# A change to a kernel

A Trainium2 kernel in Tile for eight cores. Each change is traced through the code before it is run; then its result is given, and at the end why.

## The inputs

From the reference program:

~~~python
kernel_name = 'mk_perceiver_d1_seqx_r2_3732ef'
~~~

The reference program's inputs, by name, type and shape, before any split over the cores:

~~~text
x: bfloat16 [64, 32, 512]
ctx_512: bfloat16 [64, 257, 256]
L0_xattn_Wq: bfloat16 [512, 512]
L0_xattn_Wkv: bfloat16 [1024, 256]
L0_xattn_Wo: bfloat16 [512, 512]
L0_attn_wq: bfloat16 [512, 512]
L0_attn_w_down: bfloat16 [512, 256]
L0_attn_wk_up: bfloat16 [256, 512]
L0_attn_wv_up: bfloat16 [256, 512]
L0_attn_wo: bfloat16 [512, 512]
L0_ffn_Wr: bfloat16 [512, 8]
L0_ffn_W1: bfloat16 [8, 512, 768]
L0_ffn_W2: bfloat16 [8, 768, 512]
L0_ffn_W3: bfloat16 [8, 512, 768]
~~~

## The kernel

This version passes the check below.

~~~python
import math
from contextlib import ExitStack
import ml_dtypes
import numpy as np
from concourse import mybir
from concourse.kernels.custom_comms.mesh import tile_mesh_allgather_device
BF = mybir.dt.bfloat16
F32 = mybir.dt.float32
ALU = mybir.AluOpType
ACT = mybir.ActivationFunctionType
AX = mybir.AxisListType
ALL = ("core_a", "core_b", "hbm")
NB, NQ, D, C, S, H, HD = 8, 32, 512, 256, 257, 16, 32
E, HID, CAP = 8, 768, 112
REST = 256 - CAP
NPRE = 3
NMID = 3
EPS = 1e-5
def input_shard_spec():
    return {"x": (ALL, None, None), "ctx_512": (ALL, None, None)}
def _consts():
    p = np.arange(128)
    ident = np.eye(128)
    tri = (p[:, None] <= p[None, :]).astype(np.float32)
    ones = np.ones((128, 128))
    iota = np.broadcast_to(1 + np.arange(256)[None, :], (128, 256))
    cb = np.concatenate([ident, tri, ones, iota], axis=1).astype(ml_dtypes.bfloat16)
    inv = (1.0 / 10000.0 ** (np.arange(0, HD, 2, dtype=np.float32) / HD)).astype(np.float32)
    ang = np.outer(np.arange(NQ, dtype=np.float32), inv)
    cos, sin = np.cos(ang), np.sin(ang)
    d = p % HD
    ct = cos[:, d // 2].T
    st = sin[:, d // 2].T * np.where(d % 2 == 0, -1.0, 1.0)[:, None]
    sc = 1.0 / math.sqrt(HD)
    bm = np.zeros((128, 4))
    bm[:4, :4] = np.eye(4)
    cf = np.concatenate([ct * sc, st * sc, ct, st, bm, np.full((128, 1), -0.5)], axis=1).astype(np.float32)
    return cb, cf
def kernel(tc, ins, outs):
    nc = tc.nc
    pe, act, dve, pool = nc.tensor, nc.scalar, nc.vector, nc.gpsimd
    out = outs[0]
    cb_np, cf_np = _consts()
    cb_d = nc.inline_tensor(cb_np, name="constb")
    cf_d = nc.inline_tensor(cf_np, name="constf")
    x_d = ins["x"].rearrange("b q d -> (b q) d").rearrange("(t p) d -> p t d", p=128)
    ctx_f = ins["ctx_512"].rearrange("b s c -> (b s) c")
    with ExitStack() as st:
        cst = st.enter_context(tc.sbuf_pool(name="cst", bufs=1))
        wp = st.enter_context(tc.sbuf_pool(name="wp", bufs=NPRE))
        stb = st.enter_context(ExitStack())
        bt = stb.enter_context(tc.sbuf_pool(name="bt", bufs=1))
        wk = stb.enter_context(tc.sbuf_pool(name="wk", bufs=2))
        sta = st.enter_context(ExitStack())
        at = sta.enter_context(tc.sbuf_pool(name="at", bufs=1, side="right"))
        wka = sta.enter_context(tc.sbuf_pool(name="wka", bufs=3, side="right"))
        wpt = sta.enter_context(tc.sbuf_pool(name="wpt", bufs=4, side="right"))
        psx = st.enter_context(tc.psum_pool(name="psx", bufs=1))
        ps = st.enter_context(tc.psum_pool(name="ps", bufs=2))
        ps2 = st.enter_context(tc.psum_pool(name="ps2", bufs=2))
        def bank(dt=F32):
            return ps.tile([128, 512 if dt == F32 else 1024], dt, name="bank", tag="bank")
        def bank2():
            return ps2.tile([128, 2, 512], F32, name="bank2", tag="bank2")
        X = [psx.tile([128, D], F32, name=f"X{t}") for t in range(2)]
        x_sb = cst.tile([128, 2, D], BF, name="x_sb")
        nc.sync.dma_start(out=x_sb[:], in_=x_d)
        cb = cst.tile([128, 640], BF, name="cb")
        nc.scalar.dma_start(out=cb[:], in_=cb_d[:, :])
        cf = cst.tile([128, 133], F32, name="cf")
        nc.scalar.dma_start(out=cf[:], in_=cf_d[:, :])
        WqT = at.tile([128, 4, D], BF, name="WqT")
        nc.sync.dma_start_transpose(out=WqT[:], in_=ins["L0_xattn_Wq"][:, :])
        Wk = at.tile([128, 4, C], BF, name="Wk")
        nc.scalar.dma_start(
            out=Wk[:], in_=ins["L0_xattn_Wkv"][0:D, :].rearrange("(g p) c -> p g c", p=128)
        )
        ctxT = at.tile([128, 2, 2064], BF, name="ctxT")
        WvT = at.tile([128, 2, D], BF, name="WvT")
        for k in range(2):
            nc.sync.dma_start_transpose(
                out=ctxT[:, :, k * 1024 : (k + 1) * 1024], in_=ctx_f[k * 1024 : (k + 1) * 1024, :]
            )
            if k == 0:
                nc.sync.dma_start_transpose(out=WvT[:], in_=ins["L0_xattn_Wkv"][D : 2 * D, :])
        ctxE = at.tile([8, C], BF, name="ctxE")
        nc.sync.dma_start(out=ctxE[:], in_=ctx_f[2048:2056, :])
        WoT = bt.tile([128, 4, D], BF, name="WoT")
        nc.sync.dma_start_transpose(out=WoT[:], in_=ins["L0_xattn_Wo"][:, :])
        def wload(nm, rows, cols):
            t = bt.tile([128, rows // 128, cols], BF, name="w_" + nm)
            nc.sync.dma_start(out=t[:], in_=ins[nm].rearrange("(k p) n -> p k n", p=128))
            return t
        wq = wload("L0_attn_wq", D, D)
        wku = wload("L0_attn_wk_up", C, D)
        wd = wload("L0_attn_w_down", D, C)
        wvu = wload("L0_attn_wv_up", C, D)
        wo = wload("L0_attn_wo", D, D)
        Wr = wload("L0_ffn_Wr", D, E)
        def wexp(e, wp):
            w1 = wp.tile([128, 4, HID], BF, name="w1")
            nc.sync.dma_start(out=w1[:], in_=ins["L0_ffn_W1"][e].rearrange("(k p) n -> p k n", p=128))
            w3 = wp.tile([128, 4, HID], BF, name="w3")
            nc.sync.dma_start(out=w3[:], in_=ins["L0_ffn_W3"][e].rearrange("(k p) n -> p k n", p=128))
            w2 = wp.tile([128, 6, D], BF, name="w2")
            nc.sync.dma_start(out=w2[:], in_=ins["L0_ffn_W2"][e].rearrange("(k p) n -> p k n", p=128))
            return w1, w3, w2
        wexps = {}
        for e in range(NPRE):
            wexps[e] = wexp(e, wp)
        ident = cb[:, 0:128]
        tri = cb[:, 128:256]
        ones = cb[:, 256:384]
        iota = cb[:, 384:640]
        cq, sq = cf[:, 0:32], cf[:, 32:64]
        csk = cf[:, 64:128].rearrange("p (a q) -> p a q", a=2)
        bmask = cf[0:4, 128:132]
        mhalf = cst.tile([128, 1], F32, name="mhalf")
        st.enter_context(
            tc.manual_schedule(
                engines={
                    mybir.EngineType.PE, mybir.EngineType.Activation,
                    mybir.EngineType.DVE, mybir.EngineType.Pool,
                }
            )
        )
        hz = cst.tile([128, 512], BF, name="hz")
        dve.memset(hz[:], 0.0)
        pool.memset(mhalf[:], -0.5)
        wact = cst.tile([1, 8], BF, name="wact")
        act.activation(out=wact[:], in_=hz[0:1, 0:8], func=ACT.Exp)
        def hot(n, where=None):
            for _ in range(n):
                pw_ = bank() if where is None else where
                pe.matmul(pw_[:], lhsT=hz[:, 0:128], rhs=hz[:], start=True, stop=True)
        hot(13, X[1])
        def ln_stats(src, k):
            stt = k.tile([128, 6], F32, name="ln_st")
            dve.bn_stats(out=stt[:], in_=src)
            mv = k.tile([128, 2], F32, name="ln_mv")
            dve.bn_aggr(out=mv[:], in_=stt[:])
            rs = k.tile([128, 1], F32, name="ln_rs")
            ve = k.tile([128, 1], F32, name="ln_ve")
            dve.tensor_scalar(out=ve[:], in0=mv[:, 1:2], scalar1=EPS, scalar2=None, op0=ALU.add)
            pool.tensor_tensor(out=rs[:], in0=ve[:], in1=mhalf[:], op=ALU.pow)
            return mv, rs
        def ln_apply(src, dst, mv, rs):
            dve.tensor_scalar(
                out=dst, in0=src, scalar1=mv[:, 0:1], scalar2=rs[:], op0=ALU.subtract, op1=ALU.mult
            )
        def transpose4(src):
            pt = bank(BF)
            for c in range(4):
                pe.transpose(pt[:, c * 128 : (c + 1) * 128], src[:, c * 128 : (c + 1) * 128], ident)
            return pt
        ctxL = ctxT[:, :, 0:2056].rearrange("p c (b s) -> p c b s", b=NB)
        Vl = at.tile([128, 2, D], BF, name="Vl")
        PLm = at.tile([128, H, 4, NQ], BF, name="PLm")
        QtT = at.tile([128, 2, 2, 16, 4, NQ], BF, name="QtT")
        OT = at.tile([128, 4, 256], BF, name="OT")
        Vx = at.tile([128, NB, 2, D], BF, name="Vx")
        PLt = [at.tile([128, 4, 4], BF, name=f"PL{t}") for t in range(2)]
        Ps, sms, dgs, PTs = {}, {}, {}, {}
        xnT, QT = {}, {}
        def q_ln(t):
            mv, rs = ln_stats(x_sb[:, t, :], wka)
            xn = wka.tile([128, D], BF, name="xnq", bufs=2)
            ln_apply(x_sb[:, t, :], xn[:], mv, rs)
            pt = transpose4(xn)
            xnT[t] = wka.tile([128, 4, 128], BF, name="xnT", bufs=2)
            act.copy(out=xnT[t][:], in_=pt[:, 0:512].rearrange("p (c t) -> p c t", c=4))
        def q_proj(t):
            pq = bank()
            for g in range(4):
                for k in range(4):
                    pe.matmul(
                        pq[:, g * 128 : (g + 1) * 128], lhsT=WqT[:, k, g * 128 : (g + 1) * 128],
                        rhs=xnT[t][:, k, :], start=(k == 0), stop=(k == 3),
                    )
            QT[t] = wka.tile([128, 4, 128], BF, name="QT", bufs=2)
            p4 = pq[:].rearrange("p (g t) -> p g t", g=4)
            act.activation(out=QT[t][:], in_=p4, func=ACT.Copy, scale=1.0 / math.sqrt(HD))
        def q_fold(t, gp, rows):
            tl = {}
            if len(rows) == 4:
                b2 = bank2()
                tl[0], tl[1] = b2[:, 0, :], b2[:, 1, :]
            for i in rows:
                if i not in tl:
                    tl[i] = bank()[:]
            for gg in range(2):
                g = 2 * gp + gg
                for cc in range(2):
                    for i in rows:
                        pe.matmul(
                            tl[i][:, (2 * cc + gg) * 128 : (2 * cc + gg + 1) * 128],
                            lhsT=Wk[32 * i : 32 * i + 32, g, cc * 128 : (cc + 1) * 128],
                            rhs=QT[t][32 * i : 32 * i + 32, g, :],
                            start=True, stop=True, tile_position=(32 * i, 0),
                        )
            for i in rows:
                o = QtT[:, t, :, 8 * gp : 8 * gp + 8, i, :]
                src = tl[i].rearrange("p (c n q) -> p c n q", c=2, q=NQ)
                if i % 2 == 0:
                    dve.tensor_copy(out=o, in_=src)
                else:
                    act.copy(out=o, in_=src)
        def q_fold_steps():
            for gp in range(2):
                for ip in range(2):
                    q_fold(1, gp, (2 * ip, 2 * ip + 1))
                    yield
        wqs = bt.tile([128, 4, D], BF, name="wqs")
        wkus = bt.tile([128, 2, D], BF, name="wkus")
        def swap_weights():
            for dst, src, nk in ((wqs, wq, 4), (wkus, wku, 2)):
                s4 = src[:].rearrange("p k (n two) -> p k n two", two=2)
                d4 = dst[:].rearrange("p k (n two) -> p k n two", two=2)
                for k in range(nk):
                    for a in range(2):
                        pool.tensor_copy(out=d4[:, k, :, a], in_=s4[:, k, :, 1 - a])
                    yield
        def last_keys():
            pt = bank(BF)
            for cc in range(2):
                pe.transpose(pt[:, cc * 8 : cc * 8 + 8], ctxE[:, cc * 128 : (cc + 1) * 128], cb[0:8, 0:8])
            dve.tensor_copy(
                out=ctxT[:, :, 2048:2056], in_=pt[:, 0:16].rearrange("p (c k) -> p c k", c=2)
            )
        def last_vals(t):
            pv = bank()
            for cc in range(2):
                pe.matmul(
                    pv[0:4, :], lhsT=ctxL[:, cc, 4 * t : 4 * t + 4, 256], rhs=WvT[:, cc, :],
                    start=(cc == 0), stop=(cc == 1),
                )
            act.copy(out=Vl[0:4, t, :], in_=pv[0:4, :])
        scs = {}
        def a_sc(b, gp):
            if gp == 0:
                Ps[b] = wka.tile([128, 4, S], BF, name="P")
                sms[b] = wka.tile([128, 8], F32, name="sm")
            sc = bank2()
            scs[b, gp] = sc
            for gg in range(2):
                g = 2 * gp + gg
                for cc in range(2):
                    pe.matmul(
                        sc[:, gg, 0:S], lhsT=QtT[:, b // 4, cc, 4 * g + b % 4, :, :],
                        rhs=ctxT[:, cc, b * S : (b + 1) * S], start=(cc == 0), stop=(cc == 1),
                    )
        def a_exp(b, gp):
            sc, sm = scs.pop((b, gp)), sms[b]
            dve.tensor_reduce(
                out=sm[:, 4 + 2 * gp : 6 + 2 * gp], in_=sc[:, :, 0:S], axis=AX.X, op=ALU.max, negate=True
            )
            for gg in range(2):
                g = 2 * gp + gg
                act.activation(
                    out=Ps[b][:, g, :], in_=sc[:, gg, 0:S], func=ACT.Exp,
                    bias=sm[:, 4 + g : 5 + g], accum_out=sm[:, g : g + 1],
                )
        def a_norm(b):
            rs = wka.tile([128, 4], F32, name="rs")
            dve.reciprocal(out=rs[:], in_=sms[b][:, 0:4])
            dgs[b] = dg = wka.tile([128, 4, 128], BF, name="dg", bufs=2)
            if b == NB - 1:
                for g in range(4):
                    dve.tensor_scalar(out=dg[:, g, :], in0=ident, scalar1=rs[:, g : g + 1], scalar2=None, op0=ALU.mult)
            else:
                pool.tensor_tensor(
                    out=dg[:], in0=ident.unsqueeze(1).to_broadcast([128, 4, 128]),
                    in1=rs[:].unsqueeze(2).to_broadcast([128, 4, 128]), op=ALU.mult,
                )
            pool.tensor_tensor(out=PLt[b // 4][:, :, b % 4], in0=Ps[b][:, :, 256], in1=rs[:], op=ALU.mult)
        def a_trans(b):
            PTs[b] = wpt.tile([128, 2, 512], BF, name="PT")
            for kc in range(2):
                pp = bank()
                for g in range(4):
                    pe.matmul(
                        pp[:, g * 128 : (g + 1) * 128],
                        lhsT=Ps[b][:, g, kc * 128 : (kc + 1) * 128], rhs=dgs[b][:, g, :],
                        start=True, stop=True,
                    )
                if kc == 0:
                    dve.tensor_copy(out=PTs[b][:, kc, :], in_=pp[:])
                else:
                    act.copy(out=PTs[b][:, kc, :], in_=pp[:])
        def a_vproj(b):
            for kc in range(2):
                pv = bank()
                for cc in range(2):
                    pe.matmul(
                        pv[:], lhsT=ctxT[:, cc, b * S + kc * 128 : b * S + (kc + 1) * 128], rhs=WvT[:, cc, :],
                        start=(cc == 0), stop=(cc == 1),
                    )
                if kc == 0:
                    dve.tensor_copy(out=Vx[:, b, kc, :], in_=pv[:])
                else:
                    act.copy(out=Vx[:, b, kc, :], in_=pv[:])
        def a_last(t):
            pl = bank2()
            for a in range(2):
                for g in range(4):
                    pe.matmul(
                        pl[0:4, a, g * 128 : (g + 1) * 128], lhsT=PLt[t][:, g, :], rhs=ident, start=True, stop=True
                    )
            for bb in range(4):
                src = pl[0:4, bb % 2, :].rearrange("p (h q) -> p h q", h=H)
                o, m = PLm[0:4, :, bb, :], bmask[:, bb : bb + 1]
                if bb % 2 == 0:
                    dve.tensor_scalar(out=o, in0=src, scalar1=m, scalar2=None, op0=ALU.mult)
                else:
                    act.activation(out=o, in_=src, func=ACT.Copy, scale=m)
        def a_pv(t):
            pe.matmul(X[t][:], lhsT=ident, rhs=x_sb[:, t, :], start=True, stop=False)
            po = bank()
            for g in range(4):
                for i in range(4):
                    h = 4 * g + i
                    pe.matmul(
                        po[32 * i : 32 * i + 32, g * 128 : (g + 1) * 128],
                        lhsT=Vl[:, t, 32 * h : 32 * h + 32], rhs=PLm[:, h, :, :],
                        start=True, stop=False, tile_position=(0, 32 * i),
                    )
                for bb in range(4):
                    b = 4 * t + bb
                    for kc in range(2):
                        for i in range(4):
                            h = 4 * g + i
                            pe.matmul(
                                po[32 * i : 32 * i + 32, g * 128 + bb * 32 : g * 128 + bb * 32 + 32],
                                lhsT=Vx[:, b, kc, 32 * h : 32 * h + 32],
                                rhs=PTs[b][:, kc, 32 * h : 32 * h + 32],
                                start=False, stop=(bb == 3 and kc == 1), tile_position=(0, 32 * i),
                            )
            act.copy(out=OT[:, :, t * 128 : (t + 1) * 128], in_=po[:].rearrange("p (g n) -> p g n", g=4))
        def a_out(t):
            for g in range(4):
                pe.matmul(
                    X[t][:], lhsT=OT[:, g, t * 128 : (t + 1) * 128], rhs=WoT[:, g, :],
                    start=False, stop=(g == 3),
                )
        def residual(t, keep):
            pe.matmul(X[t][:], lhsT=ident, rhs=keep[:], start=True, stop=False)
        def proj(p, w, rhs, nk, cols):
            for g in range(cols // 128):
                for k in range(nk):
                    pe.matmul(
                        p[:, g * 128 : (g + 1) * 128],
                        lhsT=w[:, k, g * 128 : (g + 1) * 128], rhs=rhs[:, k, :],
                        start=(k == 0), stop=(k == nk - 1),
                    )
        def sattn_half(t):
            mv, rs = ln_stats(X[t][:], wk)
            x1 = wk.tile([128, D], BF, name="x1")
            act.copy(out=x1[:], in_=X[t][:])
            yield
            xn = wk.tile([128, D], BF, name="xn")
            ln_apply(x1[:], xn[:], mv, rs)
            yield
            pt = transpose4(xn)
            yield
            xT = wk.tile([128, 4, 128], BF, name="xT")
            act.copy(out=xT[:], in_=pt[:, 0:512].rearrange("p (c t) -> p c t", c=4))
            yield
            lat = wk.tile([128, 2, 128], BF, name="lat")
            qa = wk.tile([128, 2, 512], BF, name="qa")
            ka = wk.tile([128, 2, 512], BF, name="ka")
            qs_ = wk.tile([128, 512], BF, name="qs_")
            V = wk.tile([128, D], BF, name="V")
            kT = wk.tile([128, 4, 128], BF, name="kT")
            qT = wk.tile([128, 4, 128], BF, name="qT")
            def rot(eng, dst, src, tab):
                eng.tensor_tensor(
                    out=dst.rearrange("p (g q) -> p g q", q=32), in0=src.rearrange("p (g q) -> p g q", q=32),
                    in1=tab.unsqueeze(1).to_broadcast([128, 16, 32]), op=ALU.mult,
                )
            def vproj(p):
                for k in range(2):
                    pe.matmul(p[:], lhsT=lat[:, k, :], rhs=wvu[:, k, :], start=(k == 0), stop=(k == 1))
            if t == 0:
                p = X[1]
                proj(p, wd, xT, 4, 256)
                yield
                act.copy(out=lat[:], in_=p[:, 0:256].rearrange("p (c t) -> p c t", c=2))
                proj(p, wq, xT, 4, 512)
                yield
                rot(dve, qa[:, 0, :], p[:], cq)
                proj(p, wqs, xT, 4, 512)
                yield
                act.copy(out=qs_[:], in_=p[:])
                proj(p, wku, lat, 2, 512)
                yield
                rot(pool, qa[:, 1, :], qs_[:], sq)
                rot(dve, ka[:, 0, :], p[:], csk[:, 0])
                proj(p, wkus, lat, 2, 512)
                yield
                rot(dve, ka[:, 1, :], p[:], csk[:, 1])
                vproj(p)
                yield
                act.copy(out=V[:], in_=p[:])
            else:
                pl = bank()
                proj(pl, wd, xT, 4, 256)
                pq = bank2()
                proj(pq[:, 0, :], wq, xT, 4, 512)
                proj(pq[:, 1, :], wqs, xT, 4, 512)
                yield
                act.copy(out=lat[:], in_=pl[:, 0:256].rearrange("p (c t) -> p c t", c=2))
                rot(dve, qa[:, 0, :], pq[:, 0, :], cq)
                yield
                act.copy(out=qs_[:], in_=pq[:, 1, :])
                rot(pool, qa[:, 1, :], qs_[:], sq)
                pk = bank2()
                proj(pk[:, 0, :], wku, lat, 2, 512)
                proj(pk[:, 1, :], wkus, lat, 2, 512)
                yield
                dve.tensor_tensor(
                    out=ka[:].rearrange("p a (g q) -> p a g q", q=32),
                    in0=pk[:].rearrange("p a (g q) -> p a g q", q=32),
                    in1=csk.unsqueeze(2).to_broadcast([128, 2, 16, 32]), op=ALU.mult,
                )
                pv = bank()
                vproj(pv)
                yield
                act.copy(out=V[:], in_=pv[:])
            dve.tensor_tensor(
                out=kT[:].rearrange("p g q -> p (g q)"), in0=ka[:, 0, :], in1=ka[:, 1, :], op=ALU.add
            )
            dve.tensor_tensor(
                out=qT[:].rearrange("p g q -> p (g q)"), in0=qa[:, 0, :], in1=qa[:, 1, :], op=ALU.add
            )
            yield
            scp = [bank2(), bank2()]
            for ip in range(2):
                for g in range(4):
                    for j in range(4):
                        for ii in range(2):
                            i = 2 * ip + ii
                            pe.matmul(
                                scp[ip][32 * j : 32 * j + 32, ii, g * 32 : (g + 1) * 32],
                                lhsT=qT[32 * i : 32 * i + 32, g, 32 * j : 32 * j + 32],
                                rhs=kT[32 * i : 32 * i + 32, g, 32 * j : 32 * j + 32],
                                start=True, stop=True, tile_position=(32 * i, 32 * j),
                            )
            s4 = [scp[ip][:, :, 0:128].rearrange("p i (g k) -> p i g k", g=4) for ip in range(2)]
            shp = [128, 2, 4, 32]
            two = range(2)
            nm = [wk.tile([128, 2, 4], F32, name="nm2") for _ in two]
            sb = [wk.tile(shp, F32, name="sb") for _ in two]
            ex = [wk.tile(shp, F32, name="ex") for _ in two]
            sm = [wk.tile([128, 2, 4], F32, name="sm2") for _ in two]
            rs = [wk.tile([128, 2, 4], F32, name="rs2") for _ in two]
            Pn = [wk.tile(shp, BF, name="Pn") for _ in two]
            PT = wk.tile([128, 4, 4, 32], BF, name="PT2")
            for i in two:
                dve.tensor_reduce(out=nm[i][:], in_=s4[i], axis=AX.X, op=ALU.max)
            for i in two:
                dve.tensor_tensor(out=sb[i][:], in0=s4[i], in1=nm[i][:].unsqueeze(3).to_broadcast(shp), op=ALU.subtract)
                act.activation(out=ex[i][:], in_=sb[i][:], func=ACT.Exp)
            yield
            hot(3 * t)
            for i in two:
                dve.tensor_reduce(out=sm[i][:], in_=ex[i][:], axis=AX.X, op=ALU.add)
            yield
            for i in two:
                dve.reciprocal(out=rs[i][:], in_=sm[i][:])
            for i in two:
                dve.tensor_tensor(out=Pn[i][:], in0=ex[i][:], in1=rs[i][:].unsqueeze(3).to_broadcast(shp), op=ALU.mult)
            yield
            for i in two:
                dve.transpose(
                    out=PT[:, 2 * i : 2 * i + 2, :, :].rearrange("p i g k -> p (i g k)"),
                    in_=Pn[i][:].rearrange("p i g k -> p (i g k)"),
                )
            yield
            O2 = wk.tile([128, 4, 4, 32], BF, name="O2")
            pos_ = [bank2(), bank2()]
            for jp in range(2):
                for g in range(4):
                    for i in range(4):
                        for jj in range(2):
                            j = 2 * jp + jj
                            h = 4 * g + i
                            pe.matmul(
                                pos_[jp][32 * i : 32 * i + 32, jj, g * 32 : (g + 1) * 32],
                                lhsT=V[32 * j : 32 * j + 32, 32 * h : 32 * h + 32],
                                rhs=PT[32 * j : 32 * j + 32, i, g, :],
                                start=True, stop=True, tile_position=(32 * j, 32 * i),
                            )
            for jp in range(2):
                o = O2[:, :, 2 * jp : 2 * jp + 2, :].rearrange("p g j q -> p j g q")
                src = pos_[jp][:, :, 0:128].rearrange("p j (g q) -> p j g q", g=4)
                if jp == 0:
                    act.copy(out=o, in_=src)
                else:
                    dve.tensor_copy(out=o, in_=src)
            yield
            residual(t, x1)
            for g in range(4):
                pe.matmul(X[t][:], lhsT=O2[:, g, :, :], rhs=wo[:, g, :], start=False, stop=(g == 3))
            yield
        xn3 = cst.tile([128, 2, D], BF, name="xn3")
        x2 = [wk.tile([128, D], BF, name="x2") for _ in range(2)]
        mask = cst.tile([128, 2, E], BF, name="mask")
        comb = cst.tile([128, 2, E], BF, name="comb")
        posm = cst.tile([128, 2, E], F32, name="posm")
        onehot = cst.tile([128, 2, E, CAP], BF, name="onehot")
        flag = cst.tile([1, 1], mybir.dt.int32, name="flag")
        lexs = {}
        def route_half(t):
            mv, rs = ln_stats(X[t][:], wk)
            act.copy(out=x2[t][:], in_=X[t][:])
            hot(6 * t, X[0])
            yield
            ln_apply(x2[t][:], xn3[:, t, :], mv, rs)
            yield
            pt = transpose4(xn3[:, t, :])
            hot(2 * t, X[0])
            yield
            xT = wk.tile([128, 4, 128], BF, name="xT")
            act.copy(out=xT[:], in_=pt[:, 0:512].rearrange("p (c t) -> p c t", c=4))
            yield
            pl = bank()
            for k in range(4):
                pe.matmul(pl[:, 0:E], lhsT=xT[:, k, :], rhs=Wr[:, k, :], start=(k == 0), stop=(k == 3))
            hot(2 * t, X[0])
            yield
            m8 = wk.tile([128, 8], F32, name="m8")
            dve.max(out=m8[:], in_=pl[:, 0:E])
            dve.tensor_scalar(out=mask[:, t, :], in0=pl[:, 0:E], scalar1=m8[:, 1:2], scalar2=None, op0=ALU.is_ge)
            d = wk.tile([128, E], F32, name="ld")
            dve.tensor_scalar(out=d[:], in0=pl[:, 0:E], scalar1=m8[:, 0:1], scalar2=None, op0=ALU.subtract)
            ex = cst.tile([128, E], F32, name=f"lex{t}")
            act.activation(out=ex[:], in_=d[:], func=ACT.Exp)
            yield
            pp = bank()
            if t == 0:
                pe.matmul(pp[:, 0:E], lhsT=tri, rhs=mask[:, 0, :], start=True, stop=True)
            else:
                pe.matmul(pp[:, 0:E], lhsT=ones, rhs=mask[:, 0, :], start=True, stop=False)
                pe.matmul(pp[:, 0:E], lhsT=tri, rhs=mask[:, 1, :], start=False, stop=True)
            hot(4 * t, X[0])
            yield
            dve.tensor_tensor(out=posm[:, t, :], in0=pp[:, 0:E], in1=mask[:, t, :], op=ALU.mult)
            for e in range(E):
                (pool if t == 0 else dve).tensor_scalar(
                    out=onehot[:, t, e, :], in0=iota[:, 0:CAP], scalar1=posm[:, t, e : e + 1], scalar2=None,
                    op0=ALU.is_equal,
                )
                if e == 3:
                    yield
            lexs[t] = ex
        def gate_weights(t):
            ex = lexs[t]
            w = cst.tile([128, E], F32, name=f"lw{t}")
            den = cst.tile([128, 1], F32, name=f"lden{t}")
            dve.tensor_tensor(out=w[:], in0=ex[:], in1=mask[:, t, :], op=ALU.mult)
            dve.tensor_reduce(out=den[:], in_=w[:], axis=AX.X, op=ALU.add)
            rd = cst.tile([128, 1], F32, name=f"lrd{t}")
            dve.reciprocal(out=rd[:], in_=den[:])
            dve.tensor_scalar(out=comb[:, t, :], in0=w[:], scalar1=rd[:], scalar2=None, op0=ALU.mult)
        def overflow_flag():
            pc = bank()
            for t in range(2):
                pe.matmul(pc[:, 0:E], lhsT=ones, rhs=mask[:, t, :], start=(t == 0), stop=(t == 1))
            mc = cst.tile([128, 1], F32, name="mc")
            dve.tensor_reduce(out=mc[:], in_=pc[:, 0:E], axis=AX.X, op=ALU.max)
            dve.tensor_scalar(out=flag[:], in0=mc[0:1, :], scalar1=float(CAP), scalar2=None, op0=ALU.is_gt)
        def chain(*gens):
            for g_ in gens:
                yield from g_
        q_ln(0)
        hot(3, X[1])
        q_proj(0)
        q_ln(1)
        pool.memset(Vl[:], 0.0)
        pool.memset(PLm[:], 0.0)
        q_fold(0, 0, range(4))
        q_fold(0, 1, range(4))
        a_sc(0, 0)
        a_exp(0, 0)
        q_proj(1)
        side = chain(q_fold_steps(), swap_weights())
        s0 = None
        def step(n=1):
            for _ in range(n):
                next(side, None)
        def step0(n=1):
            if s0 is not None:
                for _ in range(n):
                    next(s0, None)
        for b in range(NB + 1):
            if 0 < b < NB:
                a_sc(b, 0)
                a_exp(b, 0)
            if b > 0:
                a_norm(b - 1)
            step0()
            if b < NB:
                a_vproj(b)
                step()
                step0()
                a_sc(b, 1)
                a_exp(b, 1)
            step0()
            if b < 4:
                hot(2, X[1])
            if b == 5:
                a_pv(0)
            if b == NB:
                a_last(1)
            if b > 0:
                a_trans(b - 1)
            step()
            step0()
            if b == 1:
                last_keys()
            if b == 2:
                last_vals(0)
            if b == 3:
                last_vals(1)
            if b == 4:
                a_last(0)
            if b == 5:
                a_out(0)
                s0 = chain(sattn_half(0), route_half(0))
        a_pv(1)
        a_out(1)
        sta.close()
        wpr = st.enter_context(tc.sbuf_pool(name="wpr", bufs=NMID, reuse_waits="tile", side="right"))
        for e in range(NPRE, NPRE + NMID):
            wexps[e] = wexp(e, wpr)
        s1 = chain(sattn_half(1), route_half(1))
        done = object()
        while True:
            a_, b_ = next(s1, done), next(s0, done)
            if a_ is done and b_ is done:
                break
        act.activation(out=wact[:], in_=wact[:], func=ACT.Silu)
        for t in range(2):
            residual(t, x2[t])
        stb.close()
        wp2 = st.enter_context(tc.sbuf_pool(name="wp2", bufs=E - NPRE - NMID, reuse_waits="tile"))
        mo = st.enter_context(tc.sbuf_pool(name="mo", bufs=1, reuse_waits="tile"))
        wk = st.enter_context(tc.sbuf_pool(name="wkm", bufs=2, reuse_waits="tile"))
        for e in range(NPRE + NMID, E):
            wexps[e] = wexp(e, wp2)
        xgT = mo.tile([128, 4, E, CAP], BF, name="xgT")
        gate = mo.tile([CAP, E], F32, name="gate")
        scat = mo.tile([CAP, E, 2, 128], BF, name="scat")
        def gather(eg):
            for cp in range(2):
                pg = bank2()
                for cc in range(2):
                    c = 2 * cp + cc
                    for t in range(2):
                        pe.matmul(
                            pg[:, cc, 0 : 4 * CAP], lhsT=xn3[:, t, c * 128 : (c + 1) * 128],
                            rhs=onehot[:, t, 4 * eg : 4 * eg + 4, :].rearrange("p e s -> p (e s)"),
                            start=(t == 0), stop=(t == 1),
                        )
                for cc in range(2):
                    o = xgT[:, 2 * cp + cc, 4 * eg : 4 * eg + 4, :].rearrange("p e s -> p (e s)")
                    if cc == 0:
                        dve.tensor_copy(out=o, in_=pg[:, cc, 0 : 4 * CAP])
                    else:
                        act.copy(out=o, in_=pg[:, cc, 0 : 4 * CAP])
        def gates():
            pgt = bank()
            for e in range(E):
                for t in range(2):
                    pe.matmul(
                        pgt[0:CAP, e : e + 1], lhsT=onehot[:, t, e, :], rhs=comb[:, t, e : e + 1],
                        start=(t == 0), stop=(t == 1),
                    )
            dve.tensor_copy(out=gate[:], in_=pgt[0:CAP, 0:E])
        def scatter(e):
            pt = bank(BF)
            for ee in range(2):
                for t in range(2):
                    k = 2 * ee + t
                    pe.transpose(pt[0:CAP, k * 128 : (k + 1) * 128], onehot[:, t, e + ee, :], ident)
            dve.tensor_copy(
                out=scat[:, e : e + 2, :, :].rearrange("p e t n -> p (e t n)"), in_=pt[0:CAP, 0:512]
            )
        aTs, ys = {}, {}
        def ffn1(e, hh):
            w1, w3, _ = wexps[e]
            if hh == 0:
                aTs[e] = wk.tile([128, 6, CAP], BF, name="aT")
            p2 = bank2()
            for a, w_ in enumerate((w1, w3)):
                for m in range(3):
                    hc = 3 * hh + m
                    for k in range(4):
                        pe.matmul(
                            p2[:, a, m * CAP : (m + 1) * CAP],
                            lhsT=w_[:, k, hc * 128 : (hc + 1) * 128], rhs=xgT[:, k, e, :],
                            start=(k == 0), stop=(k == 3),
                        )
            sl = wk.tile([128, 3 * CAP], BF, name="sl")
            act.activation(out=sl[:], in_=p2[:, 0, 0 : 3 * CAP], func=ACT.Silu)
            dve.tensor_tensor(
                out=aTs[e][:, 3 * hh : 3 * hh + 3, :].rearrange("p m s -> p (m s)"),
                in0=sl[:], in1=p2[:, 1, 0 : 3 * CAP], op=ALU.mult,
            )
        def ffn2(e):
            py = bank()[0:CAP, :]
            for hc in range(6):
                pe.matmul(py, lhsT=aTs[e][:, hc, :], rhs=wexps[e][2][:, hc, :], start=(hc == 0), stop=(hc == 5))
            ys[e] = wk.tile([CAP, D], BF, name="y")
            act.activation(out=ys[e][:], in_=py, func=ACT.Copy, scale=gate[:, e : e + 1])
        def ffn3(e):
            for t in range(2):
                pe.matmul(X[t][:], lhsT=scat[:, e, t, :], rhs=ys[e][:], start=False, stop=(e == E - 1))
        def overflow():
            for t in range(2):
                xo = wk.tile([128, D], BF, name="xo", bufs=1)
                dve.tensor_copy(out=xo[:], in_=X[t][:])
                residual(t, xo)
            blocks = [(o, min(128, REST - o)) for o in range(0, REST, 128)]
            for e in range(E):
                w1, w3, w2 = wexps[e]
                oh = wk.tile([128, 2, REST], BF, name="oh", bufs=1)
                for t in range(2):
                    dve.tensor_scalar(
                        out=oh[:, t, :], in0=iota[:, CAP:256], scalar1=posm[:, t, e : e + 1], scalar2=None,
                        op0=ALU.is_equal,
                    )
                xg = wk.tile([128, 4, REST], BF, name="xg", bufs=1)
                for c in range(4):
                    pg = bank()
                    for t in range(2):
                        pe.matmul(
                            pg[:, 0:REST], lhsT=xn3[:, t, c * 128 : (c + 1) * 128], rhs=oh[:, t, :],
                            start=(t == 0), stop=(t == 1),
                        )
                    dve.tensor_copy(out=xg[:, c, :], in_=pg[:, 0:REST])
                aT = wk.tile([128, 6, REST], BF, name="aTo", bufs=1)
                for hc in range(6):
                    ph = bank()
                    pg = bank()
                    for p_, w_ in ((ph, w1), (pg, w3)):
                        for k in range(4):
                            pe.matmul(
                                p_[:, 0:REST], lhsT=w_[:, k, hc * 128 : (hc + 1) * 128], rhs=xg[:, k, :],
                                start=(k == 0), stop=(k == 3),
                            )
                    sl = wk.tile([128, REST], BF, name="slo", bufs=1)
                    act.activation(out=sl[:], in_=ph[:, 0:REST], func=ACT.Silu)
                    dve.tensor_tensor(out=aT[:, hc, :], in0=sl[:], in1=pg[:, 0:REST], op=ALU.mult)
                for bi, (o, n) in enumerate(blocks):
                    pgt = bank()
                    for t in range(2):
                        pe.matmul(
                            pgt[0:n, 0:1], lhsT=oh[:, t, o : o + n], rhs=comb[:, t, e : e + 1],
                            start=(t == 0), stop=(t == 1),
                        )
                    gt = wk.tile([128, 1], F32, name="gto", bufs=1)
                    dve.tensor_copy(out=gt[0:n, :], in_=pgt[0:n, 0:1])
                    ptr = bank(BF)
                    for t in range(2):
                        pe.transpose(ptr[0:n, t * 128 : (t + 1) * 128], oh[:, t, o : o + n], ident)
                    so = wk.tile([128, 256], BF, name="so", bufs=1)
                    dve.tensor_copy(out=so[0:n, :], in_=ptr[0:n, 0:256])
                    py = bank()
                    for hc in range(6):
                        pe.matmul(
                            py[0:n, :], lhsT=aT[:, hc, o : o + n], rhs=w2[:, hc, :], start=(hc == 0), stop=(hc == 5)
                        )
                    yo = wk.tile([128, D], BF, name="yo", bufs=1)
                    act.activation(out=yo[0:n, :], in_=py[0:n, :], func=ACT.Copy, scale=gt[0:n, :])
                    for t in range(2):
                        pe.matmul(
                            X[t][:], lhsT=so[0:n, t * 128 : (t + 1) * 128], rhs=yo[0:n, :],
                            start=False, stop=(e == E - 1 and bi == len(blocks) - 1),
                        )
        gather(0)
        for t in range(2):
            gate_weights(t)
        overflow_flag()
        for e in range(E + 1):
            if e < E:
                ffn1(e, 0)
            if e > 0:
                ffn2(e - 1)
            if e < E:
                ffn1(e, 1)
            if e > 0:
                ffn3(e - 1)
            if e == 0:
                gates()
                gather(1)
            if e < 4:
                scatter(2 * e)
        fv = nc.values_load(
            flag[0:1, 0:1],
            engines=(
                mybir.EngineType.PE, mybir.EngineType.Activation, mybir.EngineType.DVE,
                mybir.EngineType.Pool, mybir.EngineType.SP,
            ),
            min_val=0, max_val=1,
        )
        with tc.If(fv != 0):
            overflow()
        mine = mo.tile([128, 2, D], BF, name="mine")
        act.copy(out=mine[:, 0, :], in_=X[0][:])
        dve.tensor_copy(out=mine[:, 1, :], in_=X[1][:])
        every = mo.tile([128, 8, 2 * D], BF, name="every")
        tile_mesh_allgather_device(
            tc, every[:], mine[:].rearrange("p t d -> p (t d)"), "R p f -> S p R f",
            replica_groups=[list(range(8))],
        )
        o_d = out.rearrange("b q d -> (b q) d").rearrange("(r t p) d -> p r t d", r=8, t=2)
        ev = every[:].rearrange("p r (t d) -> p r t d", t=2)
        for r in range(8):
            (nc.sync if r % 2 else nc.scalar).dma_start(out=o_d[:, r], in_=ev[:, r])
~~~

## The check

Each version is built for the chip and then run in the instruction-level simulator with its race detector on. The run must end, and the outputs must be finite and agree with the reference within bounds. A version can fail by a data race, a semaphore race, a deadlock, NaN or inf, wrong values, a read of memory that it has not written, or a refusal by the build. The simulator fills memory that was never written with NaN and refuses most reads of bytes that still belong to an earlier tile. Tile gives a tile its slot at its first write; tiles of one tag take their slots in the order in which the code first writes them, while other ready work may be reordered; a deadlock over slots is found when the kernel is built.

## Change 1, to the kernel above

~~~diff
--- before.py
+++ after.py
@@ -180,36 +180,30 @@
             QT[t] = wka.tile([128, 4, 128], BF, name="QT", bufs=2)
             p4 = pq[:].rearrange("p (g t) -> p g t", g=4)
             act.activation(out=QT[t][:], in_=p4, func=ACT.Copy, scale=1.0 / math.sqrt(HD))
-        def q_fold(t, gp, rows):
-            tl = {}
-            if len(rows) == 4:
+        def q_fold(t, gp):
+            if t == 0:
                 b2 = bank2()
-                tl[0], tl[1] = b2[:, 0, :], b2[:, 1, :]
-            for i in rows:
-                if i not in tl:
-                    tl[i] = bank()[:]
+                tl = [b2[:, 0, :], b2[:, 1, :]]
+            else:
+                tl = [X[0][:], X[1][:]]
+            tl += [bank()[:], bank()[:]]
             for gg in range(2):
                 g = 2 * gp + gg
                 for cc in range(2):
-                    for i in rows:
+                    for i in range(4):
                         pe.matmul(
                             tl[i][:, (2 * cc + gg) * 128 : (2 * cc + gg + 1) * 128],
                             lhsT=Wk[32 * i : 32 * i + 32, g, cc * 128 : (cc + 1) * 128],
                             rhs=QT[t][32 * i : 32 * i + 32, g, :],
                             start=True, stop=True, tile_position=(32 * i, 0),
                         )
-            for i in rows:
+            for i in range(4):
                 o = QtT[:, t, :, 8 * gp : 8 * gp + 8, i, :]
                 src = tl[i].rearrange("p (c n q) -> p c n q", c=2, q=NQ)
-                if i % 2 == 0:
+                if i in (0, 2):
                     dve.tensor_copy(out=o, in_=src)
                 else:
                     act.copy(out=o, in_=src)
-        def q_fold_steps():
-            for gp in range(2):
-                for ip in range(2):
-                    q_fold(1, gp, (2 * ip, 2 * ip + 1))
-                    yield
         wqs = bt.tile([128, 4, D], BF, name="wqs")
         wkus = bt.tile([128, 2, D], BF, name="wkus")
         def swap_weights():
@@ -314,7 +308,6 @@
                 else:
                     act.activation(out=o, in_=src, func=ACT.Copy, scale=m)
         def a_pv(t):
-            pe.matmul(X[t][:], lhsT=ident, rhs=x_sb[:, t, :], start=True, stop=False)
             po = bank()
             for g in range(4):
                 for i in range(4):
@@ -337,6 +330,7 @@
                             )
             act.copy(out=OT[:, :, t * 128 : (t + 1) * 128], in_=po[:].rearrange("p (g n) -> p g n", g=4))
         def a_out(t):
+            pe.matmul(X[t][:], lhsT=ident, rhs=x_sb[:, t, :], start=True, stop=False)
             for g in range(4):
                 pe.matmul(
                     X[t][:], lhsT=OT[:, g, t * 128 : (t + 1) * 128], rhs=WoT[:, g, :],
@@ -381,23 +375,29 @@
                 for k in range(2):
                     pe.matmul(p[:], lhsT=lat[:, k, :], rhs=wvu[:, k, :], start=(k == 0), stop=(k == 1))
             if t == 0:
-                p = X[1]
+                p, r = X[1], X[0]
                 proj(p, wd, xT, 4, 256)
                 yield
                 act.copy(out=lat[:], in_=p[:, 0:256].rearrange("p (c t) -> p c t", c=2))
-                proj(p, wq, xT, 4, 512)
-                yield
-                rot(dve, qa[:, 0, :], p[:], cq)
+                yield
+                proj(r, wq, xT, 4, 512)
+                yield
+                rot(dve, qa[:, 0, :], r[:], cq)
+                yield
                 proj(p, wqs, xT, 4, 512)
                 yield
                 act.copy(out=qs_[:], in_=p[:])
-                proj(p, wku, lat, 2, 512)
-                yield
                 rot(pool, qa[:, 1, :], qs_[:], sq)
-                rot(dve, ka[:, 0, :], p[:], csk[:, 0])
+                yield
+                proj(r, wku, lat, 2, 512)
+                yield
+                rot(dve, ka[:, 0, :], r[:], csk[:, 0])
+                yield
                 proj(p, wkus, lat, 2, 512)
                 yield
                 rot(dve, ka[:, 1, :], p[:], csk[:, 1])
+                yield
+                p = r
                 vproj(p)
                 yield
                 act.copy(out=V[:], in_=p[:])
@@ -433,19 +433,19 @@
                 out=qT[:].rearrange("p g q -> p (g q)"), in0=qa[:, 0, :], in1=qa[:, 1, :], op=ALU.add
             )
             yield
-            scp = [bank2(), bank2()]
-            for ip in range(2):
+            def scores(ip):
+                p = bank2()
                 for g in range(4):
                     for j in range(4):
                         for ii in range(2):
                             i = 2 * ip + ii
                             pe.matmul(
-                                scp[ip][32 * j : 32 * j + 32, ii, g * 32 : (g + 1) * 32],
+                                p[32 * j : 32 * j + 32, ii, g * 32 : (g + 1) * 32],
                                 lhsT=qT[32 * i : 32 * i + 32, g, 32 * j : 32 * j + 32],
                                 rhs=kT[32 * i : 32 * i + 32, g, 32 * j : 32 * j + 32],
                                 start=True, stop=True, tile_position=(32 * i, 32 * j),
                             )
-            s4 = [scp[ip][:, :, 0:128].rearrange("p i (g k) -> p i g k", g=4) for ip in range(2)]
+                return p[:, :, 0:128].rearrange("p i (g k) -> p i g k", g=4)
             shp = [128, 2, 4, 32]
             two = range(2)
             nm = [wk.tile([128, 2, 4], F32, name="nm2") for _ in two]
@@ -456,9 +456,9 @@
             Pn = [wk.tile(shp, BF, name="Pn") for _ in two]
             PT = wk.tile([128, 4, 4, 32], BF, name="PT2")
             for i in two:
-                dve.tensor_reduce(out=nm[i][:], in_=s4[i], axis=AX.X, op=ALU.max)
-            for i in two:
-                dve.tensor_tensor(out=sb[i][:], in0=s4[i], in1=nm[i][:].unsqueeze(3).to_broadcast(shp), op=ALU.subtract)
+                s4 = scores(i)
+                dve.tensor_reduce(out=nm[i][:], in_=s4, axis=AX.X, op=ALU.max)
+                dve.tensor_tensor(out=sb[i][:], in0=s4, in1=nm[i][:].unsqueeze(3).to_broadcast(shp), op=ALU.subtract)
                 act.activation(out=ex[i][:], in_=sb[i][:], func=ACT.Exp)
             yield
             hot(3 * t)
@@ -477,22 +477,21 @@
                 )
             yield
             O2 = wk.tile([128, 4, 4, 32], BF, name="O2")
-            pos_ = [bank2(), bank2()]
             for jp in range(2):
+                po = bank2()
                 for g in range(4):
                     for i in range(4):
                         for jj in range(2):
                             j = 2 * jp + jj
                             h = 4 * g + i
                             pe.matmul(
-                                pos_[jp][32 * i : 32 * i + 32, jj, g * 32 : (g + 1) * 32],
+                                po[32 * i : 32 * i + 32, jj, g * 32 : (g + 1) * 32],
                                 lhsT=V[32 * j : 32 * j + 32, 32 * h : 32 * h + 32],
                                 rhs=PT[32 * j : 32 * j + 32, i, g, :],
                                 start=True, stop=True, tile_position=(32 * j, 32 * i),
                             )
-            for jp in range(2):
                 o = O2[:, :, 2 * jp : 2 * jp + 2, :].rearrange("p g j q -> p j g q")
-                src = pos_[jp][:, :, 0:128].rearrange("p j (g q) -> p j g q", g=4)
+                src = po[:, :, 0:128].rearrange("p j (g q) -> p j g q", g=4)
                 if jp == 0:
                     act.copy(out=o, in_=src)
                 else:
@@ -546,7 +545,7 @@
             yield
             dve.tensor_tensor(out=posm[:, t, :], in0=pp[:, 0:E], in1=mask[:, t, :], op=ALU.mult)
             for e in range(E):
-                (pool if t == 0 else dve).tensor_scalar(
+                dve.tensor_scalar(
                     out=onehot[:, t, e, :], in0=iota[:, 0:CAP], scalar1=posm[:, t, e : e + 1], scalar2=None,
                     op0=ALU.is_equal,
                 )
@@ -572,62 +571,62 @@
         def chain(*gens):
             for g_ in gens:
                 yield from g_
+        side = swap_weights()
+        s0 = None
+        def step0(n=1):
+            if s0 is not None:
+                for _ in range(n):
+                    next(s0, None)
         q_ln(0)
         hot(3, X[1])
         q_proj(0)
         q_ln(1)
         pool.memset(Vl[:], 0.0)
         pool.memset(PLm[:], 0.0)
-        q_fold(0, 0, range(4))
-        q_fold(0, 1, range(4))
+        q_fold(0, 0)
+        q_fold(0, 1)
         a_sc(0, 0)
+        q_proj(1)
         a_exp(0, 0)
-        q_proj(1)
-        side = chain(q_fold_steps(), swap_weights())
-        s0 = None
-        def step(n=1):
-            for _ in range(n):
-                next(side, None)
-        def step0(n=1):
-            if s0 is not None:
-                for _ in range(n):
-                    next(s0, None)
-        for b in range(NB + 1):
-            if 0 < b < NB:
+        a_vproj(0)
+        q_fold(1, 0)
+        a_sc(0, 1)
+        a_exp(0, 1)
+        q_fold(1, 1)
+        for b in range(1, NB + 1):
+            a_norm(b - 1)
+            if b < NB:
                 a_sc(b, 0)
                 a_exp(b, 0)
-            if b > 0:
-                a_norm(b - 1)
-            step0()
-            if b < NB:
+                step0()
                 a_vproj(b)
-                step()
                 step0()
                 a_sc(b, 1)
                 a_exp(b, 1)
             step0()
-            if b < 4:
+            if b < 5:
                 hot(2, X[1])
             if b == 5:
                 a_pv(0)
             if b == NB:
                 a_last(1)
-            if b > 0:
-                a_trans(b - 1)
-            step()
+            a_trans(b - 1)
+            next(side, None)
             step0()
-            if b == 1:
-                last_keys()
             if b == 2:
                 last_vals(0)
             if b == 3:
+                last_keys()
+            if b == 6:
                 last_vals(1)
             if b == 4:
                 a_last(0)
             if b == 5:
                 a_out(0)
                 s0 = chain(sattn_half(0), route_half(0))
+        step0()
         a_pv(1)
+        step0()
         a_out(1)
         sta.close()
         wpr = st.enter_context(tc.sbuf_pool(name="wpr", bufs=NMID, reuse_waits="tile", side="right"))
~~~

### Trace

1. The diff, hunk by hunk.
- `q_fold`: for `t == 1` the four targets become `X[0]`, `X[1]` and two `bank` tiles; `q_fold_steps` goes.
- `a_pv`/`a_out`: the identity matmul of `x_sb` into `X[t]` moves from the first to the second.
- `sattn_half(0)`: scratch alternates between `p = X[1]` and `r = X[0]`; more yields.
- `scores(ip)`: one `bank2` tile at a time; `po` likewise.
- `onehot`: always on DVE.
- Main loop: b runs 1 to 8; `a_norm` goes first, `last_keys` moves to b=3, `last_vals(1)` to b=6, `side` holds only `swap_weights()`, and `step0` calls move.

2. `q_fold(1, gp)`. Do four row tiles ever share a bank? `X[0]` and `X[1]` are [128, 512] F32, a full 2 KiB each, and the two `bank()` tiles are two more. Row tile i writes only `tl[i]`. The Trainium skill's PSUM page forbids two row tiles of one tiling mode in one bank × quadrant at the same time; here each bank has one. The column `(2*cc+gg)*128` matches the view `"p (c n q)"` with 2·8·32 = 512. PSUM remains 2 + 2 + 4 = 8 banks. Closed.

3. What do `X[0]` and `X[1]` hold at that time? Only `hot(13, X[1])` and `hot(3, X[1])` precede. `q_fold(1, 1)` rewrites them after the copies of `q_fold(1, 0)`, an ordinary tracked dependency. `hot(2, X[1])` at b=1..4 comes later and its results are never read. `a_out(0)` at b=5 restarts `X[0]` with `start=True`. Closed.

4. Are `QtT` and `QT` written before use? `a_sc(0, 0)` follows both folds of t=0; `a_sc(0, 1)` reads t=0, n = 8 and 12. `q_proj(1)` precedes `q_fold(1, 0)`, and batches 4..7 start at b=4, after both folds of t=1. `a_exp(0, 0)` merely follows `q_proj(1)`, which takes a `bank`, not a `bank2`. Closed.

5. `last_keys` at b=3: who reads columns 2048..2055 first? `a_sc(6, ·)` reads 1542..1798; `a_sc(7, ·)` reads 1799..2055 at b=7. `last_vals(0)` at b=2 reads columns up to 3·257+256 = 1027, present from the transposes. `last_vals(1)` at b=6 reads up to 2055, after b=3. `Vl[:, 1]` is read in `a_pv(1)` after the loop. Closed.

6. `a_norm(b - 1)` now precedes `a_sc(b, 0)`. At b=1 it needs `sms[0]`, complete after `a_exp(0, 1)` before the loop. At b=8 it supplies `PLt[1]` before `a_last(1)`. `a_last(0)` at b=4 follows `a_norm(3)`. PT has 4 slots: `a_pv(0)` at b=5 precedes `a_trans(4)`, the fifth tile. Closed.

7. `swap_weights` has 4 + 2 = 6 yields; `next(side, None)` runs at b=1..8, so `wqs` is complete at b=4 and `wkus` at b=6. Their first readers come later, at segments 9 and 13 of s0 (counted next). Closed.

8. Count s0 against the loop. At b=6 segments 1..4 run (after `a_exp(6,0)`, after `a_vproj`, after `a_exp(6,1)`, after `a_trans`); at b=7 segments 5..8; at b=8 segments 9 and 10; before `a_pv(1)` segment 11; before `a_out(1)` segment 12. The segments: 1 stats and `x1`; 2 `xn`; 3 transpose; 4 `xT`; 5 `proj(p, wd`; 6 `lat`; 7 `proj(r, wq`; 8 rot; 9 `proj(p, wqs`; 10 `qs_` and pool rot; 11 `proj(r, wku`; 12 rot; 13 `proj(p, wkus`; 14 rot; 15 `vproj` into `X[0]`; 16 `V`, `kT`, `qT`; 17 scores; 18 sums; 19 `Pn`; 20 transpose; 21 `O2`; 22 residual.
Using `X[0]` from segment 7 is harmless to t=0: `x1` was copied from it in segment 1 and segment 22 restarts it from `x1`.

9. Does `a_out(1)` destroy scratch in `X[1]`, or segment 13 destroy the result of `a_out(1)`? Segment 10 has already read `X[1]` before `a_out(1)`. Segment 13 is issued after `a_out(1)`, and it overwrites `X[1]`. In the joint loop the pair is `next(s1, done), next(s0, done)`, s1 first. Its first segment is `ln_stats(X[t][:], wk)` and `act.copy(out=x1[:], in_=X[t][:])` with t=1. Both reads of `X[1]` are therefore issued before s0's segment 13, which Tile orders behind them as a write after reads. From then on s1 uses only `x1`, until `residual(t, x1)` at its segment 15 restarts `X[1]`. s0 reads `X[1]` last in segment 14, trip 2. The value survives, with one segment to spare.

10. Does `hot(6 * t, X[0])` in `route_half(1)` hit a live `X[0]`? At trip n, s0 is in segment 12+n. s0 copies `x2[0]` in segment 23, trip 11. s1 reaches `route_half(1)` in its segment 16, trip 16. The later `residual(t, x2[t])` restarts both. Closed.

11. Slots of `bank2` in the joint loop. s1 takes `pq` in its segment 5 (trip 5) and holds it until `act.copy(out=qs_[:], in_=pq[:, 1, :])` at trip 7. In trip 5 s0 runs segment 17: `scores(0)` takes the other slot, and `scores(1)` needs one more. Is it free? The reduce and subtract of `scores(0)` are issued before the matmuls of `scores(1)` and need nothing from it, so that slot frees; the old pair of simultaneously live tiles would not have fitted. Only if slots had to rotate would `scores(1)` wait for `pq`, whose last reader sits later in the Activation queue.

12. Test rotation against the passing code. There, at b=6, segment 3 takes a `bank` for `pt`, then `a_trans(5)` takes two more of the tag's two slots before `xT` is copied on ACT. With rotation the second `pp` would wait on `pt`, whose reader is behind that `pp`'s own `act.copy`: a cycle. That code builds, so any freed slot serves. `scores(1)` takes the slot of `scores(0)`. The same situation at b=6 recurs unchanged here.

13. Remaining `bank2` uses: `pk` at trips 7 to 8; s0's two `po` at trip 9, one after the other; s1's scores at trip 10. No wait loops. `bank`: s1's `pt` trips 3 to 4, `pl` 5 to 6, `pv` 8 to 9, `hot(3)` at 11; s0's `pt` 13 to 14, `pl` 15 to 16, `pp` 17 to 18; s1's `pt` at 18 is a second live tile at most; then s1's `pl` 20 to 21, `pp` 22 to 23. Closed.

14. `wk` tiles have two slots. s0 writes `nm`, `sb`, `ex` at trip 5 and finishes with `ex` by trip 7; s1 writes its own at trip 10. `Pn` of s0 is last read at trip 8, s1 writes at 12. No new write precedes a needed read in program order.

15. In `scores` and `po`, bank `ii` (or `jj`) of the tile gets one row tile only, so row tiles do not meet in a bank. The second tile reusing the slot waits for its readers, which follow the first tile's matmuls. `rot(pool, ..., qs_[:], sq)` reads SBUF, so GpSimd never touches PSUM. `onehot` on DVE uses the same SBUF operands as the t=1 path. Closed.

16. Moving the identity into `a_out` keeps `start=True` first and four `start=False` matmuls next, with no other writer of that bank between. Closed.

17. Weighing: no fault was found. The riskiest access is `proj(p, wkus, xT...)`'s counterpart in segment 13, precisely `proj(p, wkus, lat, 2, 512)` into `X[1]` after `a_out(1)`; `a_, b_ = next(s1, done), next(s0, done)` closes it by copying `x1` first. The second risk, the slot for `scores(1)`, closes by step 12. The forecast is a pass.

Verdict before the run: it passes the check (chance of passing: 88 in 100).

### Result

The version passed the check.

## Why change 1 passed

A near version deadlocked:

~~~text
concourse.bass_interp.DeadlockException: Deadlock detected!
Tile bank2_1281 (needed by I-1314, InstMatmult from kernel.py::442) is waiting for a slot of tag 'bank2' (without tag= or offset=, a tile's tag is its name) of pool 'ps2' (bufs=2); all of that tag's slots are held by bank2_1247, bank2_1280.
If the tiles on a line above must be live at the same time, raise bufs= for their tag or give some of them another tag.
Core 0, ins I-1315, InstMatmult from kernel.py::442 deadlocked waiting for instruction I-1314, InstMatmult from kernel.py::442 to start in instruction I-1315
[cut]
~~~

From that version to this one (the hunks that bear on the fault; 2 others are left out):

~~~diff
--- before.py
+++ after.py
@@ -434,6 +434,6 @@
             )
             yield
-            scp = [bank2(), bank2()]
-            for ip in range(2):
+            def scores(ip):
+                p = bank2()
                 for g in range(4):
                     for j in range(4):
@@ -441,10 +441,10 @@
                             i = 2 * ip + ii
                             pe.matmul(
-                                scp[ip][32 * j : 32 * j + 32, ii, g * 32 : (g + 1) * 32],
+                                p[32 * j : 32 * j + 32, ii, g * 32 : (g + 1) * 32],
                                 lhsT=qT[32 * i : 32 * i + 32, g, 32 * j : 32 * j + 32],
                                 rhs=kT[32 * i : 32 * i + 32, g, 32 * j : 32 * j + 32],
                                 start=True, stop=True, tile_position=(32 * i, 32 * j),
                             )
-            s4 = [scp[ip][:, :, 0:128].rearrange("p i (g k) -> p i g k", g=4) for ip in range(2)]
+                return p[:, :, 0:128].rearrange("p i (g k) -> p i g k", g=4)
             shp = [128, 2, 4, 32]
             two = range(2)
@@ -457,7 +457,7 @@
             PT = wk.tile([128, 4, 4, 32], BF, name="PT2")
             for i in two:
-                dve.tensor_reduce(out=nm[i][:], in_=s4[i], axis=AX.X, op=ALU.max)
-            for i in two:
-                dve.tensor_tensor(out=sb[i][:], in0=s4[i], in1=nm[i][:].unsqueeze(3).to_broadcast(shp), op=ALU.subtract)
+                s4 = scores(i)
+                dve.tensor_reduce(out=nm[i][:], in_=s4, axis=AX.X, op=ALU.max)
+                dve.tensor_tensor(out=sb[i][:], in0=s4, in1=nm[i][:].unsqueeze(3).to_broadcast(shp), op=ALU.subtract)
                 act.activation(out=ex[i][:], in_=sb[i][:], func=ACT.Exp)
             yield
~~~

The tightest place is tag `bank2` of `ps2`, two slots, in the joint loop. On the fifth trip `sattn_half(1)` writes `pq = bank2()`, and its last reader `act.copy(out=qs_[:], in_=pq[:, 1, :])` is issued only on the seventh. On that same fifth trip `sattn_half(0)` reaches its scores. One slot is left.

The near version wrote `scp = [bank2(), bank2()]` and issued the matmuls of both tiles before either `tensor_reduce`. The message fits this: `bank2_1281` waits while `bank2_1247` and `bank2_1280` hold the slots. The message gives no variable names, but its line 442 is the `pe.matmul(` of the score loop, and its numbers fit: the 32 matmuls into `pq` lie between 1247 and 1280, and the 32 into the first score tile between 1281 and 1314. So these are the second score tile, `pq`, and the first score tile. Under `manual_schedule` each listed engine keeps its written order. On DVE the subtract that last reads the first score tile stands behind the second tile's `tensor_reduce`, which waits for the blocked matmul. Both readers of `pq` stand further on, behind that blocked work on DVE and Activation.

`scores(i)` takes one tile, and the reduce and subtract that read it are written before the next tile's matmuls, so its slot comes back without touching `pq`. `po = bank2()` with its copy inside the `jp` loop does the same for the output. The deciding rule, from the message: tiles of a tag live at once may not exceed `bufs`.

On a chip. No chip run of this version is shown, and a pass in the simulator leaves that open.

The trace in hindsight. Steps 11 and 12 decided it: the held `pq`, the one remaining slot, and a `scores(0)` slot freed before `scores(1)`.

Step 13's bound on `bank` holds on a recount: `pp` of `route_half(0)`, written on trip 17, is read on trip 18 by s0 after s1 has written its `pt`, so two are live, which the tag's two slots hold. Its list of `bank2` uses leaves out s1's two `po` tiles on trip 14; nothing else holds that tag then.

Step 9 is false in its last words, "with one segment to spare": on trip 1 s0's segment 13 directly follows s1's first segment, so no segment is spare. Its conclusion, that the value survives, is right.

Step 12 inferred slot behaviour from the passing kernel; the pass settles that doubt for this build.

To carry over. When generators that share a PSUM tag are interleaved differently, list which tiles are live on each trip, and check that each tile's readers are written before the first write of a tile that needs its slot.
